# A change to a kernel

A Trainium2 kernel in raw Bass for eight cores. Each change is traced through the code before it is run; then its result is given, and at the end why.

## The inputs

From the reference program:

~~~python
kernel_name = 'mk_seq_postln_d1_jaxref_1024_c28d5e'
def setup_inputs(seed: int = 0):
    np.random.seed(seed)
    _w = jnp.asarray
    def _L0_attn_setup():
        import jax, jax.numpy as jnp
        import numpy as np
        DIM = 1024
        B, S = (4, 4096)
        key = jax.random.key(seed)
        ks = jax.random.split(key, 8)
        scale = 1.0 / np.sqrt(DIM)
        x = jax.random.normal(ks[0], (B, S, DIM), dtype=jnp.float32)
        Wk = jax.random.normal(ks[1], (DIM, DIM), dtype=jnp.float32) * scale
        Wv = jax.random.normal(ks[2], (DIM, DIM), dtype=jnp.float32) * scale
        Wr = jax.random.normal(ks[3], (DIM, DIM), dtype=jnp.float32) * scale
        Wo = jax.random.normal(ks[4], (DIM, DIM), dtype=jnp.float32) * scale
        time_decay = jax.random.normal(ks[5], (DIM,), dtype=jnp.float32) * 0.01 - 5.0
        time_first = jax.random.normal(ks[6], (DIM,), dtype=jnp.float32) * 0.01
        return {'x': x, 'Wk': Wk, 'Wv': Wv, 'Wr': Wr, 'Wo': Wo, 'time_decay': time_decay, 'time_first': time_first}
    _L0_attn_in = _L0_attn_setup()
    def _L0_ffn_setup():
        import jax, jax.numpy as jnp
        import numpy as np
        IN_F = 1024
        OUT_F = 1024
        N_EXPERTS = 8
        TOP_K = 2
        key = jax.random.key(seed)
        ks = jax.random.split(key, 5)
        scale_in = 1.0 / np.sqrt(IN_F)
        x = jax.random.normal(ks[0], (4, 2048, IN_F), dtype=jnp.float32)
        W_experts = jax.random.uniform(ks[1], (N_EXPERTS, OUT_F, IN_F), jnp.float32, -scale_in, scale_in)
        b_experts = jax.random.uniform(ks[2], (N_EXPERTS, OUT_F), jnp.float32, -scale_in, scale_in)
        W_router = jax.random.uniform(ks[3], (N_EXPERTS, IN_F), jnp.float32, -scale_in, scale_in)
        b_router = jax.random.uniform(ks[4], (N_EXPERTS,), jnp.float32, -scale_in, scale_in)
        return {'x': x, 'W_experts': W_experts, 'b_experts': b_experts, 'W_router': W_router, 'b_router': b_router}
    _L0_ffn_in = _L0_ffn_setup()
    _d = {
        "L0_attn_x": _L0_attn_in["x"],
        "L0_attn_Wk": _L0_attn_in["Wk"],
        "L0_attn_Wv": _L0_attn_in["Wv"],
        "L0_attn_Wr": _L0_attn_in["Wr"],
        "L0_attn_Wo": _L0_attn_in["Wo"],
        "L0_attn_time_decay": _L0_attn_in["time_decay"],
        "L0_attn_time_first": _L0_attn_in["time_first"],
        "L0_ffn_W_experts": _L0_ffn_in["W_experts"],
        "L0_ffn_b_experts": _L0_ffn_in["b_experts"],
        "L0_ffn_W_router": _L0_ffn_in["W_router"],
        "L0_ffn_b_router": _L0_ffn_in["b_router"],
    }
    _x0 = _d["L0_attn_x"]
    _d["L0_attn_x"] = jax.random.normal(jax.random.fold_in(jax.random.key(seed), 1), (8, 2048, 1024), dtype=_x0.dtype)
    del _x0
    return _d
~~~

## The kernel

This version passes the check below. Parts that the changes do not touch are left out, as marked.

~~~python
import numpy as np
import concourse.bass as bass
import concourse.mybir as mybir
from concourse.bass_utils import run_bass_kernel_spmd
from contextlib import ExitStack
F32 = mybir.dt.float32
BF16 = mybir.dt.bfloat16
I32 = mybir.dt.int32
AF = mybir.ActivationFunctionType
ALU = mybir.AluOpType
AX = mybir.AxisListType
T = 2048
D = 1024
DC = 8
NE = 8
NCH = 4
TT = 16
GT = (8, 4, 4)
G0 = (0, 8, 12)
EARLY = 9
NT = 39
REACH = (23, 31, NT)
TD = 11
TL = 4
PT = (29, 31, 33, 35, 37)
EPS = 1e-5
W0 = 16512
SEQ = [(c, ec) for c in (0, 1) for ec in range(DC)] + [(2, ec) for ec in range(5)]
# ... lines 29 to 31 left out
POS = {unit: u for u, unit in enumerate(SEQ)}
def build_nc():
    nc = bass.Bass("TRN2", target_bir_lowering=False)
    xh = nc.dram_tensor("xh", [NCH, 4, 128, 1024], F32, kind="ExternalInput").ap()
    xt = nc.dram_tensor("xt", [T, D], F32, kind="ExternalInput").ap()
    wp = nc.dram_tensor("wp", [DC, 3, 128, 1024], F32, kind="ExternalInput").ap()
    wo = nc.dram_tensor("wo", [D, D], F32, kind="ExternalInput").ap()
    we = nc.dram_tensor("we", [NE, D, D], F32, kind="ExternalInput").ap()
    wrt = nc.dram_tensor("wrt", [128, DC * NE], F32, kind="ExternalInput").ap()
    brt = nc.dram_tensor("brt", [128, NE], F32, kind="ExternalInput").ap()
    bex = nc.dram_tensor("bex", [NE, D], F32, kind="ExternalInput").ap()
    td = nc.dram_tensor("td", [128, DC], F32, kind="ExternalInput").ap()
    tf = nc.dram_tensor("tf", [128, DC], F32, kind="ExternalInput").ap()
    out = nc.dram_tensor("out", [T, D], F32, kind="ExternalOutput").ap()
    xs_d = nc.dram_tensor("xs_d", [NT * 128, D], BF16).ap()
    ys_d = nc.dram_tensor("ys_d", [NT * 128, D], BF16).ap()
    with ExitStack() as outer:
        def osb(name, shape, dt=F32, st=outer):
            return st.enter_context(nc.sbuf_tensor(name, shape, dt))
        def sem(name):
            return outer.enter_context(nc.semaphore(name))
# ... lines 53 to 55 left out
        W = [osb(f"W{dc}", [128, NE * 1024], BF16) for dc in range(DC)]
# ... lines 57 to 62 left out
        brt_sb = osb("brt_sb", [128, NE])
# ... lines 64 to 69 left out
        eidx = osb("eidx", [128, NE])
        kthr = osb("kthr", [128, 32])
        jidx = osb("jidx", [128, NT])
        seg = [osb(f"seg{n}", [128, 8 * n], BF16) for n in (8, 4)]
        seg.append(seg[1])
        bns = osb("bns", [128, 24])
        mv1, mv2 = osb("mv1", [128, 2 * TT]), osb("mv2", [128, 2 * TT])
        rs1 = osb("rs1", [128, TT])
# ... lines 78 to 83 left out
        lg = [osb(f"lg{g}", [128, 8 * GT[g]]) for g in range(3)]
        oh = [osb(f"oh{g}", [128, 16 * GT[g]]) for g in range(3)]
        rca, rcb = osb("rca", [128, 64]), osb("rcb", [128, 64])
        rcc = osb("rcc", [128, 128])
        rcd = osb("rcd", [128, 32])
        selb = osb("selb", [128, 64], BF16)
        incb = osb("incb", [128, 64], BF16)
        mx1, mx2 = osb("mx1", [128, TT]), osb("mx2", [128, TT])
# ... lines 92 to 99 left out
        slot = osb("slot", [128, 2 * TT], I32)
        gate = osb("gate", [128, 2 * TT])
        den = osb("den", [128, TT])
        gd = [osb(f"gd{g}", [128, 8 * GT[g]], BF16) for g in range(3)]
        with ExitStack() as ph0:
            iota_c = osb("iota_c", [128, 128], I32, ph0)
            cmpA = osb("cmpA", [128, 32 * 8], BF16, ph0)
# ... lines 107 to 114 left out
        ph1.close()
        xsT = [osb(f"xsT{i}", [128, 1024], BF16) for i in range(4)]
        yb = [osb(f"yb{i}", [128, 1024], BF16) for i in range(2)]
        g1b = [osb(f"g1b{i}", [128, 1024], BF16) for i in range(2)]
        g2b = [osb(f"g2b{i}", [128, 1024], BF16) for i in range(2)]
        rows = [osb(f"rows{i}", [128, 1024], BF16) for i in range(2)]
        bexb = osb("bexb", [NE, D], BF16)
        gT = osb("gT", [NE, 1024], BF16)
        with ExitStack() as ph2:
            cmpB = osb("cmpB", [128, 30 * 32], BF16, ph2)
        z = [osb(f"z{i}", [128, 1024]) for i in range(3)]
        psR = outer.enter_context(nc.psum_tensor("psR", [128, 512], F32))
        psY = outer.enter_context(nc.psum_tensor("psY", [128, 1024], F32))
        with ExitStack() as q1:
            psT = q1.enter_context(nc.psum_tensor("psT", [128, 1024], BF16))
        psB = outer.enter_context(nc.psum_tensor("psB", [128, 512], F32))
        with ExitStack() as q2:
            psP = [q2.enter_context(nc.psum_tensor(f"psP{i}", [128, 512], F32)) for i in range(4)]
        pr = [outer.enter_context(nc.psum_tensor(f"pr{i}", [128, 1024], F32)) for i in range(2)]
        ring = [psY] + pr
# ... lines 135 to 142 left out
        d_sc = [sem(f"d_sc{g}") for g in range(3)]
        d_xs = [sem(f"d_xs{i}") for i in range(4)]
        d_ys = [sem(f"d_ys{i}") for i in range(2)]
        d_g1 = [sem(f"d_g1_{i}") for i in range(2)]
        d_g2 = [sem(f"d_g2_{i}") for i in range(2)]
        d_rows = [sem(f"d_rows{i}") for i in range(2)]
        pe_xt, xt_ev = sem("pe_xt"), sem("xt_ev")
        d_gt = [sem(f"d_gt{i}") for i in range(TL)]
# ... lines 151 to 157 left out
        dve_step, act_step = sem("dve_step"), sem("act_step")
        pe_y, y_done, ln_done, x1_done = sem("pe_y"), sem("y_done"), sem("ln_done"), sem("x1_done")
        pe_tp, x1T_ev, pe_rt = sem("pe_tp"), sem("x1T_ev"), sem("pe_rt")
        sel_done, pe_rank, slot_done, te_done = sem("sel_done"), sem("pe_rank"), sem("slot_done"), sem("te_done")
        dl_done, ex_done, gate_done = sem("dl_done"), sem("ex_done"), sem("gate_done")
        pe_fm, yb_ev = sem("pe_fm"), sem("yb_ev")
        pe_gt, gT_ev, pe_bia, bia_done = sem("pe_gt"), sem("gT_ev"), sem("pe_bia"), sem("bia_done")
        dg_done, pe_sum = sem("dg_done"), sem("pe_sum")
        z1_done, z_done, ln2_done, o_done = sem("z1_done"), sem("z_done"), sem("ln2_done"), sem("o_done")
        def xcol(c, dc):
            o = 7 * 1024 + dc % 2 * 512
            return W[c % 2 * 4 + dc // 2][:, o:o + 512]
        def turned(j):
            return len([i for i in range(j % 4, j + 1, 4) if i not in PT])
        def fbuf(j):
            return pr[j % 2] if j < 8 else ring[(j - 8) % 3]
        def wcol(ec, kind, dc):
            n = ec * 3 + kind
            o = (4 + n // 8) * 1024 + dc * 128
            return W[n % 8][:, o:o + 128]
# ... lines 178 to 182 left out
        def _(g):
# ... lines 184 to 255 left out
            for grp in (1, 2):
                g.wait_ge(slot_done, grp + 1)
                g.wait_ge(x1_done, G0[grp] + GT[grp])
                scatter(range(G0[grp], G0[grp] + GT[grp]), d_sc[grp])
                if grp == 1:
                    g.wait_ge(pe_rt, TT)
                    g.dma_start(out=bexb[:], in_=bex[:, :]).then_inc(d_bex, 16)
            def gather(t, k, dst, s):
                rows = REACH[(t >= 8) + (t >= 12)] * 128
                g.indirect_dma_start(
                    out=dst[:], out_offset=None, in_=ys_d[0:rows, :],
                    in_offset=bass.IndirectOffsetOnAxis(ap=slot[:, k * TT + t:k * TT + t + 1], axis=0)
                ).then_inc(s, 16)
            def stored(grp):
                for i in range(2):
                    g.wait_ge(d_ys[i], 16 * len(range(i, REACH[grp], 2)))
            stored(0)
            for t in range(TD + 1):
                if t == G0[1]:
                    stored(1)
                if t >= 2:
                    g.wait_ge(z_done, t - 1)
                gather(t, 0, g1b[t % 2], d_g1[t % 2])
                gather(t, 1, g2b[t % 2], d_g2[t % 2])
            stored(2)
            for t in range(TT - TL, TT):
                gather(t, 0, gt[t - TT + TL][0], d_gt[t - TT + TL])
                gather(t, 1, gt[t - TT + TL][1], d_gt[t - TT + TL])
        @block.tensor
        def _(t):
            te_reg = t.alloc_register("te_reg")
            def unit(u):
                c, ec = SEQ[u]
                for kind in range(3):
                    done = (pe_v, pe_k, pe_r)[kind]
                    n = 3 * u + kind
                    if c == 0:
                        t.wait_ge(d_w[ec * 3 + kind], 16)
                    if c and ec == 0 and kind == 0:
                        t.wait_ge(d_x[c], 64)
                    if n >= 4:
                        t.wait_ge((v_ev, kv_done, th_ev)[(n - 4) % 3], (n - 4) // 3 + 1)
                    for dc in range(DC):
                        if n == 0 and dc % 2 == 0:
                            t.wait_ge(d_x0[dc // 2], 16)
                        ins = t.matmul(psP[n % 4][:, :], wcol(ec, kind, dc), xcol(c, dc),
                                       start=(dc == 0), stop=(dc == DC - 1))
                    ins.then_inc(done, 1)
            def omm(i):
                c = i // 4
                ps = psY if i < 12 else ring[(i - 12) % 3]
                if i == 0:
                    t.wait_ge(d_wo, 16)
                if i == 13:
                    t.wait_ge(v_ev, 32)
                    t.wait_ge(kv_done, 32)
                    t.wait_ge(th_ev, 32)
                if 1 <= i <= 12:
                    t.wait_ge(y_done, i)
                if i == 15:
                    t.wait_ge(y_done, 13)
                for dc in range(DC):
                    t.wait_ge(attn_done, POS[c, dc] + 1)
                    for h in range(2):
                        ins = t.matmul(ps[:, h * 512:(h + 1) * 512],
                                       X1[:, i * 1024 + dc * 128:i * 1024 + (dc + 1) * 128],
                                       wob[:, dc * 1024 + h * 512:dc * 1024 + (h + 1) * 512],
                                       start=(dc == 0), stop=(dc == DC - 1))
                ins.then_inc(pe_y, 1)
            def otr(i):
                t.wait_ge(x1_done, i + 1)
                if i == 0:
                    t.wait_ge(consts_done, 1)
                else:
                    t.wait_ge(x1T_ev, i)
                for dc in range(DC):
                    ins = t.transpose(psT[:, dc * 128:(dc + 1) * 128],
                                      X1[:, i * 1024 + dc * 128:i * 1024 + (dc + 1) * 128], ident[:])
                ins.then_inc(pe_tp, 1)
            def ort(i):
                t.wait_ge(x1T_ev, i + 1)
                if i == 0:
                    t.wait_ge(d_wrt, 16)
                if i == 8:
                    t.wait_ge(slot_done, 1)
                if i == 12:
                    t.wait_ge(sel_done, 2)
                for dc in range(DC):
                    ins = t.matmul(psR[:, i * 8:(i + 1) * 8], x1T[:, dc * 128:(dc + 1) * 128],
                                   wrt_sb[:, dc * 8:(dc + 1) * 8], start=(dc == 0), stop=(dc == DC - 1))
                ins.then_inc(pe_rt, 1)
            def rank(grp):
                nt = GT[grp]
                n, o = nt * 8, 128
                t.wait_ge(sel_done, grp + 1)
                if grp:
                    t.wait_ge(slot_done, grp)
                ps = psY if grp else psR
                if grp == 1:
                    t.wait_ge(y_done, TT)
                t.matmul(ps[:, o:o + n], low_q[:], selb[:, 0:n], start=True, stop=False)
                t.matmul(ps[:, o:o + n], sum_q[:], incb[:, 0:n], start=False, stop=True)
                t.matmul(ps[:, 256:264], sum_q[:], bass.AP(incb, nt - 1, [[64, 128], [nt, 8]]),
                         start=True, stop=True).then_inc(pe_rank, 1)
            def fmm(j):
# ... lines 361 to 368 left out
                if j in PT:
                    t.wait_ge(xt_ev, PT.index(j) + 1)
                else:
                    t.wait_ge(d_xs[j % 4], 16 * turned(j))
                if j < 2:
                    t.wait_ge(y_done, 14 + j)
                elif j < 8:
                    t.wait_ge(yb_ev, j - 1)
                elif j == 8:
# ... lines 378 to 397 left out
            def xtr(m):
# ... lines 399 to 403 left out
                for dc in range(DC):
                    ins = t.transpose(psT[:, dc * 128:(dc + 1) * 128], rows[m % 2][:, dc * 128:(dc + 1) * 128],
                                      ident[:])
                ins.then_inc(pe_xt, 1)
            def gtr(b):
                t.wait_ge(gate_done, (1, 3)[b])
                if b == 0:
                    t.wait_ge(x1T_ev, TT)
                else:
                    t.wait_ge(bia_done, 8)
                for k in range(8):
                    i = b * 8 + k
                    grp = (i >= 8) + (i >= 12)
                    nt = GT[grp]
                    src = bass.AP(gd[grp], i - G0[grp], [[8 * nt, 128], [nt, 8]])
                    ins = t.transpose(psT[0:8, k * 128:(k + 1) * 128], src, ident[:])
                ins.then_inc(pe_gt, 1)
            def bias(i):
                t.wait_ge(gT_ev, i // 8 + 1)
                if i == 0:
                    t.wait_ge(d_bex, 16)
                    t.wait_ge(slot_done, 3)
                else:
                    t.wait_ge(bia_done, i)
                for h, ps in ((0, psB), (1, psR)):
                    ins = t.matmul(ps[:, :], gT[:, i % 8 * 128:(i % 8 + 1) * 128], bexb[:, h * 512:(h + 1) * 512],
                                   start=True, stop=True)
                ins.then_inc(pe_bia, 1)
            def total(i):
                n = i - TD
                t.wait_ge(bia_done, TT)
                if n < 3:
                    t.wait_ge(yb_ev, NT - 2 + n)
                else:
                    t.wait_ge(o_done, i - 2)
                for h in range(2):
                    hs = slice(h * 512, (h + 1) * 512)
                    t.matmul(fbuf(NT + n)[:, hs], ident[:], X1[:, i * 1024 + h * 512:i * 1024 + (h + 1) * 512],
                             start=True, stop=False)
            def add(i):
                n = i - TD
                t.wait_ge(dg_done, n + 1)
                if i == TD:
                    t.wait_ge(d_g1[i % 2], 16 * (i // 2 + 1))
                    t.wait_ge(d_g2[i % 2], 16 * (i // 2 + 1))
                    got = (g1b[i % 2], g2b[i % 2])
                else:
                    t.wait_ge(d_gt[i - TT + TL], 32)
                    got = gt[i - TT + TL]
                for k in range(2):
                    for h in range(2):
                        hs = slice(h * 512, (h + 1) * 512)
                        ins = t.matmul(fbuf(NT + n)[:, hs], dcol_of(i, k), got[k][:, hs], start=False, stop=(k == 1))
                ins.then_inc(pe_sum, 1)
            for u in range(24):
                unit(u)
                if u >= 8 and u % 2:
                    i = u // 2 - 4
                    if i >= 2:
                        ort(i - 2)
                    if i:
                        otr(i - 1)
                    omm(i)
            unit(24)
            ort(6)
            otr(7)
# ... lines 470 to 473 left out
            omm(8)
            unit(28)
            rank(0)
            omm(9)
            unit(29)
            otr(8)
            omm(10)
            unit(30)
            ort(8)
            otr(9)
            omm(11)
            unit(31)
            ort(9)
            otr(10)
            omm(12)
            ort(10)
            otr(11)
            omm(13)
            ort(11)
            otr(12)
            omm(14)
            omm(15)
            ort(12)
            otr(13)
            for j in range(NT):
                fmm(j)
                if j == 0:
                    rank(1)
                if j == 3:
                    rank(2)
                if j == 5:
                    gtr(0)
                if 10 <= j < 18:
                    bias(j - 10)
                if j == 18:
                    gtr(1)
                if 19 <= j < 27:
                    bias(j - 11)
                if j + 2 in PT:
                    xtr(PT.index(j + 2))
            for i in range(TD, TD + 3):
                total(i)
            add(TD)
            for k in range(36):
                t.matmul(psB[:, :], ident[:], X1[:, TD * 1024:TD * 1024 + 512], start=True, stop=True)
            for i in range(TD + 1, TD + 3):
                add(i)
            for i in range(TD + 3, TT):
                total(i)
                add(i)
        @block.vector
        def _(v):
            nstep = 0
            def step(ins):
                nonlocal nstep
                nstep += 1
                ins.then_inc(dve_step, 1)
                v.wait_ge(dve_step, nstep)
            def ts(o, i, s1, op0, s2=None, op1=None):
                if op1 is None:
                    return v.tensor_scalar(out=o, in0=i, scalar1=s1, scalar2=None, op0=op0)
                return v.tensor_scalar(out=o, in0=i, scalar1=s1, scalar2=s2, op0=op0, op1=op1)
            def tt(o, a, b, op):
                return v.tensor_tensor(out=o, in0=a, in1=b, op=op)
            def unit(u):
                c, ec = SEQ[u]
                b = u % 2
                v.wait_ge(v_ev, u + 1)
                v.wait_ge(pe_k, u + 1)
                if u:
                    v.wait_ge(attn_done, u)
                tt(kv[:], psP[(3 * u + 1) % 4][:, :], vb[b][:], ALU.mult).then_inc(kv_done, 1)
                if c == 0:
                    v.memset(st[:, 0:1], 0.0)
                else:
                    v.tensor_copy(out=st[:, 0:1], in_=carry[:, ec:ec + 1])
                v.wait_ge(kv_done, u + 1)
                step(v.tensor_tensor_scan(out=st[:, 1:513], data0=bass.AP(dcol, ec, [[DC, 128], [0, 512]]),
                                          data1=kv[:], initial=0.0 if c == 0 else carry[:, ec:ec + 1],
                                          op0=ALU.mult, op1=ALU.add))
                if c < NCH - 1:
                    v.tensor_copy(out=carry[:, ec:ec + 1], in_=st[:, 512:513])
                step(v.scalar_tensor_tensor(out=kv[:], in0=kv[:], scalar=eucol[:, ec:ec + 1],
                                            in1=st[:, 0:512], op0=ALU.mult, op1=ALU.add))
                v.wait_ge(th_ev, u + 1)
                v.scalar_tensor_tensor(
                    out=bass.AP(X1, c * 4096 + ec * 128, [[TT * 1024, 128], [1024, 4], [1, 128]]),
                    in0=th[b][:].rearrange("p (i t) -> p i t", i=4), scalar=1.0,
                    in1=kv[:].rearrange("p (i t) -> p i t", i=4),
                    op0=ALU.add, op1=ALU.mult).then_inc(attn_done, 1)
            def moments(src, k, mv, neg, done):
                b = k % 2
                v.bn_stats(out=bns[:, b * 12:b * 12 + 6], in_=src[:, 0:512])
                step(v.bn_stats(out=bns[:, b * 12 + 6:b * 12 + 12], in_=src[:, 512:1024]))
                step(v.bn_aggr(out=mv[:, 2 * k:2 * k + 2], in_=bns[:, b * 12:b * 12 + 12]))
                ts(neg[:, k:k + 1], mv[:, 2 * k:2 * k + 1], -1.0, ALU.mult).then_inc(done, 1)
            def norm(i):
                ps = psY if i < 12 else ring[(i - 12) % 3]
                y = xr[i % 3]
                v.wait_ge(pe_y, i + 1)
                v.wait_ge(d_xr[i % 3], 16 * (i // 3 + 1))
                tt(y[:], ps[:, :], y[:], ALU.add).then_inc(y_done, 1)
                v.wait_ge(y_done, i + 1)
                moments(y, i, mv1, neg1, ln_done)
            def views(grp):
                nt = GT[grp]
                def et(buf, o=0):
                    return bass.AP(buf, o, [[buf.shape[1], 128], [nt, 8], [1, nt]])
# ... lines 582 to 585 left out
                def per_exp(buf, o=0):
                    return bass.AP(buf, o, [[buf.shape[1], 128], [1, 8], [0, nt]])
# ... lines 588 to 597 left out
            def top2(grp):
                nt, et, te_, per_tile, per_exp = views(grp)
                t0 = G0[grp]
                own = slice(t0, t0 + nt)
                n = nt * 8
                o = oh[grp]
                v.wait_ge(pe_rt, t0 + nt)
                step(tt(et(lg[grp]), bass.AP(psR, t0 * 8, [[512, 128], [1, 8], [8, nt]]), per_exp(brt_sb), ALU.add))
                for k, src, m in ((0, lg[grp], mx1), (1, rcb, mx2)):
                    if k:
                        step(v.scalar_tensor_tensor(out=rcb[:, 0:n], in0=o[:, 0:n], scalar=-1e30,
                                                    in1=lg[grp][:, 0:n], op0=ALU.mult, op1=ALU.add))
                    step(v.reduce_max(out=m[:, own], in_=te_(src), axis=AX.X))
                    step(tt(et(rca), et(src), per_tile(m), ALU.is_equal))
                    step(tt(et(rca), et(rca), per_exp(eidx), ALU.mult))
                    step(v.tensor_reduce(out=rf[:, own], in_=te_(rca), axis=AX.X, op=ALU.min))
                    step(tt(et(o, k * n), et(rca), per_tile(rf), ALU.is_equal))
                step(tt(selb[:, 0:n], o[:, 0:n], o[:, n:2 * n], ALU.add))
                v.tensor_tensor_scan(out=incb[:, 0:n], data0=seg[grp][:, 0:n], data1=selb[:, 0:n],
                                     initial=0.0, op0=ALU.mult, op1=ALU.add).then_inc(sel_done, 1)
            def slots(grp):
                nt, et, te_, per_tile, per_exp = views(grp)
                n = nt * 8
                here = slice(grp * 8, grp * 8 + 8)
                new = slice(8 + grp * 8, 16 + grp * 8)
                v.wait_ge(pe_rank, grp + 1)
                ps = psY if grp else psR
                rk = bass.AP(ps, 128, [[ps.shape[1], 128], [nt, 8], [1, nt]])
                if grp == 0:
                    v.wait_ge(attn_done, 29)
                    cmp3 = cmpA[:, 0:256].rearrange("p (e k) -> p e k", e=8)
                    step(tt(cmp3, bass.AP(psR, 256, [[512, 128], [1, 8], [0, 32]]),
                            bass.AP(kthr, 0, [[32, 128], [0, 8], [1, 32]]), ALU.is_ge))
                    step(v.reduce_sum(out=nfull[:], in_=cmp3[:, :, 0:16], axis=AX.X))
                    step(v.reduce_sum(out=ceil[:, 0:8], in_=cmp3[:, :, 16:32], axis=AX.X))
                    v.tensor_copy(out=segs[:, 0:8], in_=nfull[:])
                    step(tt(segs[:, 8:16], ceil[:, 0:8], nfull[:], ALU.subtract))
                    step(v.tensor_tensor_scan(out=cend[:, 0:16], data0=one32[:, 0:16], data1=segs[:, 0:16],
                                              initial=0.0, op0=ALU.mult, op1=ALU.add))
                    step(tt(cbeg[:, 0:16], cend[:, 0:16], segs[:, 0:16], ALU.subtract))
                    step(tt(tsm[:], cbeg[:, 8:16], nfull[:], ALU.subtract))
                    step(tt(delt[:, 0:8], tsm[:], cbeg[:, 0:8], ALU.subtract))
                    step(tt(et(rcb), rk, per_exp(nfull), ALU.is_ge))
                    step(tt(et(rcb), et(rcb), per_exp(delt), ALU.mult))
                    step(tt(et(rca), rk, per_exp(cbeg), ALU.add))
                    step(tt(rca[:, 0:n], rca[:, 0:n], rcb[:, 0:n], ALU.add))
                else:
                    last = slice(grp * 8 - 8, grp * 8)
                    step(tt(cnts[:, here], ps[:, 256:264], cnts[:, last], ALU.add))
                    cmp3 = cmpB[:, 0:128].rearrange("p (e k) -> p e k", e=8)
                    step(tt(cmp3, bass.AP(cnts, grp * 8, [[3 * NE, 128], [1, 8], [0, 16]]),
                            bass.AP(kthr, 16, [[32, 128], [0, 8], [1, 16]]), ALU.is_ge))
                    step(v.reduce_sum(out=ceil[:, here], in_=cmp3, axis=AX.X))
                    step(tt(segs[:, new], ceil[:, here], ceil[:, last], ALU.subtract))
                    step(v.tensor_tensor_scan(out=cend[:, new], data0=one32[:, 0:8], data1=segs[:, new],
                                              initial=cend[:, 7 + grp * 8:8 + grp * 8], op0=ALU.mult, op1=ALU.add))
                    step(tt(cbeg[:, new], cend[:, new], segs[:, new], ALU.subtract))
                    step(tt(delt[:, here], cbeg[:, new], ceil[:, last], ALU.subtract))
                    step(tt(delt[:, here], delt[:, here], tsm[:], ALU.subtract))
                    if grp == 2:
                        step(tt(delt[:, here], delt[:, here], delt[:, last], ALU.subtract))
                    step(tt(et(rcd), rk, per_exp(cnts, grp * 8 - 8), ALU.add))
                    step(tt(et(rca), et(rcd), per_exp(tsm), ALU.add))
                    for b in range(grp):
                        step(tt(et(rcb), et(rcd), per_exp(ceil, b * 8), ALU.is_ge))
                        step(tt(et(rcb), et(rcb), per_exp(delt, b * 8 + 8), ALU.mult))
                        step(tt(rca[:, 0:n], rca[:, 0:n], rcb[:, 0:n], ALU.add))
                both = pairs(grp, rca)
                if grp == 0:
                    v.tensor_copy(out=cnts[:, 0:8], in_=psR[:, 256:264])
                ts(bass.AP(slot, G0[grp], [[2 * TT, 128], [TT, 2], [1, nt]]), both, 128.0,
                   ALU.mult).then_inc(slot_done, 1)
# ... lines 670 to 682 left out
            def below(grp):
                nt, et, te_, per_tile, per_exp = views(grp)
                tt(et(rca), et(lg[grp]), per_tile(mx1), ALU.subtract).then_inc(dl_done, 1)
# ... lines 686 to 696 left out
            def bias(i):
                v.wait_ge(pe_bia, i + 1)
                if i in G0:
                    grp = G0.index(i)
                    v.wait_ge(d_sc[grp], 32 * GT[grp])
                for h, ps in ((0, psB), (1, psR)):
                    o = i * 1024 + h * 512
                    ins = tt(X1[:, o:o + 512], ps[:, :], X1[:, o:o + 512], ALU.add)
                ins.then_inc(bia_done, 1)
            def combine(i):
                zi = z[i % 3]
                if i >= 3:
                    v.wait_ge(d_out[i % 3], 16 * (i // 3))
                if i == 0:
                    v.wait_ge(bia_done, TT)
                v.wait_ge(d_g1[i % 2], 16 * (i // 2 + 1))
                v.scalar_tensor_tensor(out=zi[:], in0=g1b[i % 2][:], scalar=gate[:, i:i + 1],
                                       in1=X1[:, i * 1024:(i + 1) * 1024],
                                       op0=ALU.mult, op1=ALU.add).then_inc(z1_done, 1)
                v.wait_ge(z1_done, i + 1)
                v.wait_ge(d_g2[i % 2], 16 * (i // 2 + 1))
                v.scalar_tensor_tensor(out=zi[:], in0=g2b[i % 2][:], scalar=gate[:, TT + i:TT + i + 1], in1=zi[:],
                                       op0=ALU.mult, op1=ALU.add).then_inc(z_done, 1)
                v.wait_ge(z_done, i + 1)
                moments(zi, i, mv2, neg2, ln2_done)
            def diagonals(i):
# ... lines 723 to 725 left out
            v.memset(sum_q[:], 1.0 / 128)
            v.memset(one32[:], 1.0)
            v.memset(eps[:], EPS)
            v.memset(seg[0][:], 1.0)
            v.memset(seg[1][:], 1.0)
            v.memset(W[7][:, 3 * 1024:4 * 1024], 0.0).then_inc(zero_done, 1)
            step(v.memset(carry[:], 0.0))
            v.memset(bass.AP(seg[0], 0, [[64, 128], [8, 8]]), 0.0)
            v.memset(bass.AP(seg[1], 0, [[32, 128], [4, 8]]), 0.0)
            v.wait_ge(iota_done, 1)
            ts(kthr[:, 16:32], kthr[:, 16:32], 1.0 / 128, ALU.add)
            ts(ident[:], iota_c[:], 0.0, ALU.is_equal)
            ts(low_q[:], iota_c[:], 0.0, ALU.is_le, -1.0 / 128, ALU.mult).then_inc(consts_done, 1)
            v.wait_ge(decay_done, 1)
            for u in range(32):
                if u == POS[3, 0]:
                    v.wait_ge(d_small, 48)
                unit(u)
                if 8 <= u < 24 and u % 2:
                    norm(u // 2 - 4)
                if u == 26:
                    top2(0)
                if 27 <= u < 31:
                    norm(u - 19)
                if u == 28:
                    slots(0)
                    experts(0, EARLY, 8)
                    below(0)
                if u == 30:
                    gates(0)
            norm(12)
            norm(13)
            top2(1)
            norm(14)
            norm(15)
            slots(1)
            top2(2)
# ... lines 763 to 778 left out
        def _(s):
            nstep = 0
            def step(ins):
                nonlocal nstep
                nstep += 1
                ins.then_inc(act_step, 1)
                s.wait_ge(act_step, nstep)
# ... lines 786 to 792 left out
            def vcopy(u):
                s.wait_ge(pe_v, u + 1)
                if u >= 2:
                    s.wait_ge(kv_done, u - 1)
                s.activation(out=vb[u % 2][:], in_=psP[3 * u % 4][:, :], func=AF.Copy,
                             scale=0.5).then_inc(v_ev, 1)
            def rgate(u):
                s.wait_ge(pe_r, u + 1)
                if u >= 2:
                    s.wait_ge(attn_done, u - 1)
                s.activation(out=th[u % 2][:], in_=psP[(3 * u + 2) % 4][:, :], func=AF.Tanh,
                             scale=0.5).then_inc(th_ev, 1)
# ... lines 805 to 808 left out
            def apply(i):
                s.wait_ge(ln_done, i + 1)
                scale_shift(i, mv1, neg1, rs1, nm1, 0)
                s.activation(out=X1[:, i * 1024:(i + 1) * 1024], in_=xr[i % 3][:], func=AF.Identity,
                             scale=rs1[:, i:i + 1], bias=nm1[:, i:i + 1]).then_inc(x1_done, 1)
                if i + 3 < TT:
                    s.wait_ge(x1_done, i + 1)
                    s.dma_start(out=xr[i % 3][:], in_=xt[(i + 3) * 128:(i + 4) * 128, :]).then_inc(d_xr[i % 3], 16)
            def x1t(i):
                s.wait_ge(pe_tp, i + 1)
                if i:
                    s.wait_ge(pe_rt, i)
                s.copy(out=x1T[:], in_=psT[:, :]).then_inc(x1T_ev, 1)
            def ysb(j):
                s.wait_ge(pe_fm, j + 1)
                if j == 0:
                    s.wait_ge(x1_done, TT)
                if j >= 2:
                    s.wait_ge(d_ys[j % 2], 16 * (j // 2))
                s.copy(out=yb[j % 2][:], in_=fbuf(j)[:, :]).then_inc(yb_ev, 1)
# ... lines 829 to 840 left out
            def xtc(m):
                j = PT[m]
                s.wait_ge(pe_xt, m + 1)
                s.wait_ge(pe_fm, j - 3)
                s.copy(out=xsT[j % 4][:], in_=psT[:, :]).then_inc(xt_ev, 1)
            def ex(grp):
                n = GT[grp] * 8
                s.wait_ge(dl_done, grp + 1)
                s.activation(out=rcb[:, 0:n], in_=rca[:, 0:n], func=AF.Exp).then_inc(ex_done, 1)
            def gtc(b):
                s.wait_ge(pe_gt, b + 1)
                s.copy(out=gT[:], in_=psT[0:8, :]).then_inc(gT_ev, 1)
            def applied(i):
                s.preload_act_table_set("natural_log_exp_and_others")
                apply(i)
                s.preload_act_table_set("exp_and_others")
            for u in range(32):
                vcopy(u)
                if 12 <= u <= 24 and u % 2 == 0:
                    x1t(u // 2 - 6)
                if 10 <= u <= 24 and u % 2 == 0:
                    applied(u // 2 - 5)
                if u == 25:
                    x1t(7)
                if u >= 30:
                    x1t(u - 22)
                if u >= 28:
                    applied(u - 20)
                if u == 30:
                    ex(0)
                rgate(u)
            s.preload_act_table_set("natural_log_exp_and_others")
            x1t(10)
            apply(12)
            x1t(11)
            apply(13)
            x1t(12)
            x1t(13)
            apply(14)
            apply(15)
            x1t(14)
            x1t(15)
            nf = 0
            for j in range(NT):
                ysb(j)
                if j in (6, 7):
                    ex(j - 5)
                if j in (5, 18):
                    gtc((j - 5) // 13)
                if j + 2 in PT:
                    xtc(PT.index(j + 2))
                if j in (27, 29, 30, 31, 33, 34, 35, 37, 38):
                    final(nf)
                    nf += 1
            for i in range(nf, TT):
# ... lines 896 to 940 left out
_NC_CACHE = None
def kernel(L0_attn_x, L0_attn_Wk, L0_attn_Wv, L0_attn_Wr, L0_attn_Wo,
# ... lines 943 to 945 left out
    B = L0_attn_x.shape[0]
# ... lines 947 to 968 left out
    if _NC_CACHE is None:
        _NC_CACHE = build_nc()
# ... lines 971 to 974 left out
~~~

## The check

Each version is built for the chip and then run in the instruction-level simulator with its race detector on. The run must end, and the outputs must be finite and agree with the reference within bounds. A version can fail by a data race, a semaphore race, a deadlock, NaN or inf, wrong values, a read of memory that it has not written, or a refusal by the build. The simulator fills memory that was never written with NaN and refuses most reads of bytes that still belong to an earlier tile.

## Change 1, to the kernel above

~~~diff
--- before.py
+++ after.py
@@ -70,8 +70,7 @@
         eidx = osb("eidx", [128, NE])
         kthr = osb("kthr", [128, 32])
         jidx = osb("jidx", [128, NT])
-        seg = [osb(f"seg{n}", [128, 8 * n], BF16) for n in (8, 4)]
-        seg.append(seg[1])
+        seg = [osb(f"seg{g}", [128, 8 * GT[g]], BF16) for g in range(3)]
         bns = osb("bns", [128, 24])
         mv1, mv2 = osb("mv1", [128, 2 * TT]), osb("mv2", [128, 2 * TT])
         rs1 = osb("rs1", [128, TT])
@@ -115,11 +114,16 @@
         ph1.close()
         xsT = [osb(f"xsT{i}", [128, 1024], BF16) for i in range(4)]
         yb = [osb(f"yb{i}", [128, 1024], BF16) for i in range(2)]
-        g1b = [osb(f"g1b{i}", [128, 1024], BF16) for i in range(2)]
-        g2b = [osb(f"g2b{i}", [128, 1024], BF16) for i in range(2)]
+        with ExitStack() as ph3:
+            bexb = osb("bexb", [NE, D], BF16, ph3)
+            gT = osb("gT", [NE, 1024], BF16, ph3)
+        g1b, g2b = [], []
+        for i in range(3):
+            g1b.append(osb(f"g1b{i}", [128, 1024], BF16))
+            g2b.append(osb(f"g2b{i}", [128, 1024], BF16))
+        g1b.append(g1b.pop(0))
+        g2b.append(g2b.pop(0))
         rows = [osb(f"rows{i}", [128, 1024], BF16) for i in range(2)]
-        bexb = osb("bexb", [NE, D], BF16)
-        gT = osb("gT", [NE, 1024], BF16)
         with ExitStack() as ph2:
             cmpB = osb("cmpB", [128, 30 * 32], BF16, ph2)
         z = [osb(f"z{i}", [128, 1024]) for i in range(3)]
@@ -143,8 +147,9 @@
         d_sc = [sem(f"d_sc{g}") for g in range(3)]
         d_xs = [sem(f"d_xs{i}") for i in range(4)]
         d_ys = [sem(f"d_ys{i}") for i in range(2)]
-        d_g1 = [sem(f"d_g1_{i}") for i in range(2)]
-        d_g2 = [sem(f"d_g2_{i}") for i in range(2)]
+        d_g1 = [sem(f"d_g1_{i}") for i in range(3)]
+        d_g2 = [sem(f"d_g2_{i}") for i in range(3)]
+        d_g12 = sem("d_g12")
         d_rows = [sem(f"d_rows{i}") for i in range(2)]
         pe_xt, xt_ev = sem("pe_xt"), sem("xt_ev")
         d_gt = [sem(f"d_gt{i}") for i in range(TL)]
@@ -158,6 +163,7 @@
         dve_step, act_step = sem("dve_step"), sem("act_step")
         pe_y, y_done, ln_done, x1_done = sem("pe_y"), sem("y_done"), sem("ln_done"), sem("x1_done")
         pe_tp, x1T_ev, pe_rt = sem("pe_tp"), sem("x1T_ev"), sem("pe_rt")
+        lg_done = sem("lg_done")
         sel_done, pe_rank, slot_done, te_done = sem("sel_done"), sem("pe_rank"), sem("slot_done"), sem("te_done")
         dl_done, ex_done, gate_done = sem("dl_done"), sem("ex_done"), sem("gate_done")
         pe_fm, yb_ev = sem("pe_fm"), sem("yb_ev")
@@ -169,6 +175,10 @@
             return W[c % 2 * 4 + dc // 2][:, o:o + 512]
         def turned(j):
             return len([i for i in range(j % 4, j + 1, 4) if i not in PT])
+        def group(i):
+            return (i >= G0[1]) + (i >= G0[2])
+        def obuf(i):
+            return psY if i < 11 else pr[i % 2]
         def fbuf(j):
             return pr[j % 2] if j < 8 else ring[(j - 8) % 3]
         def wcol(ec, kind, dc):
@@ -261,9 +271,8 @@
                     g.wait_ge(pe_rt, TT)
                     g.dma_start(out=bexb[:], in_=bex[:, :]).then_inc(d_bex, 16)
             def gather(t, k, dst, s):
-                rows = REACH[(t >= 8) + (t >= 12)] * 128
                 g.indirect_dma_start(
-                    out=dst[:], out_offset=None, in_=ys_d[0:rows, :],
+                    out=dst[:], out_offset=None, in_=ys_d[0:REACH[group(t)] * 128, :],
                     in_offset=bass.IndirectOffsetOnAxis(ap=slot[:, k * TT + t:k * TT + t + 1], axis=0)
                 ).then_inc(s, 16)
             def stored(grp):
@@ -273,10 +282,15 @@
             for t in range(TD + 1):
                 if t == G0[1]:
                     stored(1)
-                if t >= 2:
-                    g.wait_ge(z_done, t - 1)
-                gather(t, 0, g1b[t % 2], d_g1[t % 2])
-                gather(t, 1, g2b[t % 2], d_g2[t % 2])
+                if t == 2:
+                    g.wait_ge(bia_done, TT)
+                if t >= 3:
+                    g.wait_ge(z_done, t - 2)
+                gather(t, 0, g1b[t % 3], d_g1[t % 3])
+                gather(t, 1, g2b[t % 3], d_g2[t % 3])
+            g.wait_ge(pe_xt, len(PT))
+            gather(TD + 1, 0, rows[0], d_g12)
+            gather(TD + 1, 1, rows[1], d_g12)
             stored(2)
             for t in range(TT - TL, TT):
                 gather(t, 0, gt[t - TT + TL][0], d_gt[t - TT + TL])
@@ -303,17 +317,17 @@
                     ins.then_inc(done, 1)
             def omm(i):
                 c = i // 4
-                ps = psY if i < 12 else ring[(i - 12) % 3]
+                ps = obuf(i)
                 if i == 0:
                     t.wait_ge(d_wo, 16)
-                if i == 13:
+                if i == 11:
                     t.wait_ge(v_ev, 32)
                     t.wait_ge(kv_done, 32)
                     t.wait_ge(th_ev, 32)
-                if 1 <= i <= 12:
+                if 1 <= i <= 10:
                     t.wait_ge(y_done, i)
-                if i == 15:
-                    t.wait_ge(y_done, 13)
+                if i >= 13:
+                    t.wait_ge(y_done, i - 1)
                 for dc in range(DC):
                     t.wait_ge(attn_done, POS[c, dc] + 1)
                     for h in range(2):
@@ -338,8 +352,8 @@
                     t.wait_ge(d_wrt, 16)
                 if i == 8:
                     t.wait_ge(slot_done, 1)
-                if i == 12:
-                    t.wait_ge(sel_done, 2)
+                if i == G0[2]:
+                    t.wait_ge(lg_done, 2)
                 for dc in range(DC):
                     ins = t.matmul(psR[:, i * 8:(i + 1) * 8], x1T[:, dc * 128:(dc + 1) * 128],
                                    wrt_sb[:, dc * 8:(dc + 1) * 8], start=(dc == 0), stop=(dc == DC - 1))
@@ -352,7 +366,7 @@
                     t.wait_ge(slot_done, grp)
                 ps = psY if grp else psR
                 if grp == 1:
-                    t.wait_ge(y_done, TT)
+                    t.wait_ge(y_done, 11)
                 t.matmul(ps[:, o:o + n], low_q[:], selb[:, 0:n], start=True, stop=False)
                 t.matmul(ps[:, o:o + n], sum_q[:], incb[:, 0:n], start=False, stop=True)
                 t.matmul(ps[:, 256:264], sum_q[:], bass.AP(incb, nt - 1, [[64, 128], [nt, 8]]),
@@ -371,7 +385,7 @@
                 else:
                     t.wait_ge(d_xs[j % 4], 16 * turned(j))
                 if j < 2:
-                    t.wait_ge(y_done, 14 + j)
+                    t.wait_ge(y_done, 15 + j)
                 elif j < 8:
                     t.wait_ge(yb_ev, j - 1)
                 elif j == 8:
@@ -413,7 +427,7 @@
                     t.wait_ge(bia_done, 8)
                 for k in range(8):
                     i = b * 8 + k
-                    grp = (i >= 8) + (i >= 12)
+                    grp = group(i)
                     nt = GT[grp]
                     src = bass.AP(gd[grp], i - G0[grp], [[8 * nt, 128], [nt, 8]])
                     ins = t.transpose(psT[0:8, k * 128:(k + 1) * 128], src, ident[:])
@@ -444,9 +458,12 @@
                 n = i - TD
                 t.wait_ge(dg_done, n + 1)
                 if i == TD:
-                    t.wait_ge(d_g1[i % 2], 16 * (i // 2 + 1))
-                    t.wait_ge(d_g2[i % 2], 16 * (i // 2 + 1))
-                    got = (g1b[i % 2], g2b[i % 2])
+                    t.wait_ge(d_g1[i % 3], 16 * (i // 3 + 1))
+                    t.wait_ge(d_g2[i % 3], 16 * (i // 3 + 1))
+                    got = (g1b[i % 3], g2b[i % 3])
+                elif i == TD + 1:
+                    t.wait_ge(d_g12, 32)
+                    got = rows
                 else:
                     t.wait_ge(d_gt[i - TT + TL], 32)
                     got = gt[i - TT + TL]
@@ -457,12 +474,21 @@
                 ins.then_inc(pe_sum, 1)
             for u in range(24):
                 unit(u)
-                if u >= 8 and u % 2:
-                    i = u // 2 - 4
+                if u in (10, 12, 14, 16):
+                    i = u // 2 - 5
                     if i >= 2:
                         ort(i - 2)
                     if i:
                         otr(i - 1)
+                    omm(i)
+                if u == 17:
+                    ort(2)
+                    omm(4)
+                    otr(3)
+                if u in (19, 21, 23):
+                    i = u // 2 - 4
+                    ort(i - 2)
+                    otr(i - 1)
                     omm(i)
             unit(24)
             ort(6)
@@ -474,16 +500,16 @@
             omm(8)
             unit(28)
             rank(0)
-            omm(9)
             unit(29)
             otr(8)
-            omm(10)
+            omm(9)
             unit(30)
             ort(8)
+            unit(31)
             otr(9)
+            omm(10)
+            ort(9)
             omm(11)
-            unit(31)
-            ort(9)
             otr(10)
             omm(12)
             ort(10)
@@ -492,9 +518,9 @@
             ort(11)
             otr(12)
             omm(14)
-            omm(15)
             ort(12)
             otr(13)
+            omm(15)
             for j in range(NT):
                 fmm(j)
                 if j == 0:
@@ -503,21 +529,21 @@
                     rank(2)
                 if j == 5:
                     gtr(0)
-                if 10 <= j < 18:
-                    bias(j - 10)
-                if j == 18:
+                if 7 <= j < 15:
+                    bias(j - 7)
+                if j == 15:
                     gtr(1)
-                if 19 <= j < 27:
-                    bias(j - 11)
+                if 16 <= j < 24:
+                    bias(j - 8)
                 if j + 2 in PT:
                     xtr(PT.index(j + 2))
             for i in range(TD, TD + 3):
                 total(i)
             add(TD)
-            for k in range(36):
+            add(TD + 1)
+            for k in range(28):
                 t.matmul(psB[:, :], ident[:], X1[:, TD * 1024:TD * 1024 + 512], start=True, stop=True)
-            for i in range(TD + 1, TD + 3):
-                add(i)
+            add(TD + 2)
             for i in range(TD + 3, TT):
                 total(i)
                 add(i)
@@ -568,7 +594,7 @@
                 step(v.bn_aggr(out=mv[:, 2 * k:2 * k + 2], in_=bns[:, b * 12:b * 12 + 12]))
                 ts(neg[:, k:k + 1], mv[:, 2 * k:2 * k + 1], -1.0, ALU.mult).then_inc(done, 1)
             def norm(i):
-                ps = psY if i < 12 else ring[(i - 12) % 3]
+                ps = obuf(i)
                 y = xr[i % 3]
                 v.wait_ge(pe_y, i + 1)
                 v.wait_ge(d_xr[i % 3], 16 * (i // 3 + 1))
@@ -602,7 +628,9 @@
                 n = nt * 8
                 o = oh[grp]
                 v.wait_ge(pe_rt, t0 + nt)
-                step(tt(et(lg[grp]), bass.AP(psR, t0 * 8, [[512, 128], [1, 8], [8, nt]]), per_exp(brt_sb), ALU.add))
+                tt(et(lg[grp]), bass.AP(psR, t0 * 8, [[512, 128], [1, 8], [8, nt]]), per_exp(brt_sb),
+                   ALU.add).then_inc(lg_done, 1)
+                v.wait_ge(lg_done, grp + 1)
                 for k, src, m in ((0, lg[grp], mx1), (1, rcb, mx2)):
                     if k:
                         step(v.scalar_tensor_tensor(out=rcb[:, 0:n], in0=o[:, 0:n], scalar=-1e30,
@@ -709,13 +737,13 @@
                     v.wait_ge(d_out[i % 3], 16 * (i // 3))
                 if i == 0:
                     v.wait_ge(bia_done, TT)
-                v.wait_ge(d_g1[i % 2], 16 * (i // 2 + 1))
-                v.scalar_tensor_tensor(out=zi[:], in0=g1b[i % 2][:], scalar=gate[:, i:i + 1],
+                v.wait_ge(d_g1[i % 3], 16 * (i // 3 + 1))
+                v.scalar_tensor_tensor(out=zi[:], in0=g1b[i % 3][:], scalar=gate[:, i:i + 1],
                                        in1=X1[:, i * 1024:(i + 1) * 1024],
                                        op0=ALU.mult, op1=ALU.add).then_inc(z1_done, 1)
                 v.wait_ge(z1_done, i + 1)
-                v.wait_ge(d_g2[i % 2], 16 * (i // 2 + 1))
-                v.scalar_tensor_tensor(out=zi[:], in0=g2b[i % 2][:], scalar=gate[:, TT + i:TT + i + 1], in1=zi[:],
+                v.wait_ge(d_g2[i % 3], 16 * (i // 3 + 1))
+                v.scalar_tensor_tensor(out=zi[:], in0=g2b[i % 3][:], scalar=gate[:, TT + i:TT + i + 1], in1=zi[:],
                                        op0=ALU.mult, op1=ALU.add).then_inc(z_done, 1)
                 v.wait_ge(z_done, i + 1)
                 moments(zi, i, mv2, neg2, ln2_done)
@@ -726,12 +754,12 @@
             v.memset(sum_q[:], 1.0 / 128)
             v.memset(one32[:], 1.0)
             v.memset(eps[:], EPS)
-            v.memset(seg[0][:], 1.0)
-            v.memset(seg[1][:], 1.0)
+            for g in range(3):
+                v.memset(seg[g][:], 1.0)
             v.memset(W[7][:, 3 * 1024:4 * 1024], 0.0).then_inc(zero_done, 1)
             step(v.memset(carry[:], 0.0))
-            v.memset(bass.AP(seg[0], 0, [[64, 128], [8, 8]]), 0.0)
-            v.memset(bass.AP(seg[1], 0, [[32, 128], [4, 8]]), 0.0)
+            for g in range(3):
+                v.memset(bass.AP(seg[g], 0, [[8 * GT[g], 128], [GT[g], 8]]), 0.0)
             v.wait_ge(iota_done, 1)
             ts(kthr[:, 16:32], kthr[:, 16:32], 1.0 / 128, ALU.add)
             ts(ident[:], iota_c[:], 0.0, ALU.is_equal)
@@ -741,22 +769,25 @@
                 if u == POS[3, 0]:
                     v.wait_ge(d_small, 48)
                 unit(u)
-                if 8 <= u < 24 and u % 2:
+                if u in (10, 12, 14, 16):
+                    norm(u // 2 - 5)
+                if u in (17, 19, 21, 23):
                     norm(u // 2 - 4)
                 if u == 26:
                     top2(0)
-                if 27 <= u < 31:
-                    norm(u - 19)
+                if u == 27:
+                    norm(8)
                 if u == 28:
                     slots(0)
+                if u == 29:
+                    norm(9)
                     experts(0, EARLY, 8)
                     below(0)
                 if u == 30:
                     gates(0)
-            norm(12)
-            norm(13)
+            for i in range(10, 15):
+                norm(i)
             top2(1)
-            norm(14)
             norm(15)
             slots(1)
             top2(2)
@@ -856,26 +887,28 @@
                 s.preload_act_table_set("exp_and_others")
             for u in range(32):
                 vcopy(u)
-                if 12 <= u <= 24 and u % 2 == 0:
+                if u in (13, 15, 17):
                     x1t(u // 2 - 6)
-                if 10 <= u <= 24 and u % 2 == 0:
+                if u in (18, 20, 22, 24):
+                    x1t(u // 2 - 6)
+                if u in (11, 13, 15, 17):
+                    applied(u // 2 - 5)
+                if u in (18, 20, 22, 24):
                     applied(u // 2 - 5)
                 if u == 25:
                     x1t(7)
-                if u >= 30:
-                    x1t(u - 22)
-                if u >= 28:
-                    applied(u - 20)
+                if u == 30:
+                    x1t(8)
+                if u in (28, 30):
+                    applied(u // 2 - 6)
                 if u == 30:
                     ex(0)
                 rgate(u)
             s.preload_act_table_set("natural_log_exp_and_others")
-            x1t(10)
-            apply(12)
-            x1t(11)
-            apply(13)
-            x1t(12)
-            x1t(13)
+            x1t(9)
+            for i in range(10, 14):
+                apply(i)
+                x1t(i)
             apply(14)
             apply(15)
             x1t(14)
@@ -885,11 +918,11 @@
                 ysb(j)
                 if j in (6, 7):
                     ex(j - 5)
-                if j in (5, 18):
-                    gtc((j - 5) // 13)
+                if j in (5, 15):
+                    gtc((j - 5) // 10)
                 if j + 2 in PT:
                     xtc(PT.index(j + 2))
-                if j in (27, 29, 30, 31, 33, 34, 35, 37, 38):
+                if j in (27, 28, 30, 31, 32, 34, 35, 36, 38):
                     final(nf)
                     nf += 1
             for i in range(nf, TT):
~~~

### Trace

1. The diff in order.
 - `seg`: three buffers, widths 64, 32, 32, replace two plus an alias.
 - SBUF: `bexb` and `gT` move into `ph3`, which closes. `g1b`/`g2b` become three each, and the first of each is rotated to index 2. `rows` stays.
 - Semaphores: three `d_g1`, three `d_g2`, new `d_g12` and `lg_done`.
 - `group`, `obuf`: `psY` for i < 11, then `pr[i % 2]`.
 - Pool queue: a modulo-3 ring, a `bia_done` wait at t=2, and a gather of tile TD+1 into `rows` ahead of `stored(2)`.
 - `omm`, `ort`, `rank`, `fmm`: y_done thresholds, and `lg_done` in place of `sel_done`.
 - `add`: modulo 3, and tile 12 taken from `rows`.
 - PE, DVE and ACT orders for omm/otr/ort/norm/apply/x1t; bias moved to j=7..14 and 16..23; `gtr(1)` and `gtc(1)` at j=15; the `final` list shifted.

2. `seg`. Memsets of 1.0 for g=0,1,2 precede `step(v.memset(carry[:], 0.0))`; the zeroing patterns use strides 8, 4, 4 on rows of 64, 32, 32. Shapes agree with `data0=seg[grp][:, 0:n]`, n = 64, 32, 32. Closed.

3. Do `g1b[2]` and `g2b[2]` share bytes with `bexb` and `gT`? Each is 2048 bytes per partition, and the first-allocated pair follows the closed `ph3`, so after `pop(0)` index 2 is the shared one. First use is t=2, behind `g.wait_ge(bia_done, TT)`. `bia_done` 16 follows `pe_bia` 16, so the last reads of `gT` and `bexb` are complete. The `bexb` load keeps `g.wait_ge(pe_rt, TT)`. Closed by the wait at t=2.

4. Gather ring. For t=3, `z_done` 2 is waited although slot 0 needs only combine(0), which is `z_done` 1: `t - 2` = 1, exact. For t=11 the wait is 9, so combine(8), the last user of slot 2, is done. Counts: tile 11 is the fourth use of slot 2, and `16 * (11 // 3 + 1)` = 64. Combine(9) on slot 0 waits 64, the fourth use. Closed.

5. New gather of tile 12, as printed:
 `g.wait_ge(pe_xt, len(PT))`
 `gather(TD + 1, 0, rows[0], d_g12)`
 `gather(TD + 1, 1, rows[1], d_g12)`
 `stored(2)`
 On the destination: `pe_xt` 5 means the fifth `xtr` has finished reading `rows`, so the overwrite is ordered. On the source: `group(12)` = (12>=8)+(12>=12) = 2, so the view is `ys_d[0:REACH[2]*128]`, 39 tiles. Question: who has waited for stores of tiles 31..38? The last such wait was `stored(1)` at t=8, for `REACH[1]` = 31: 16 stores on `d_ys[0]` and 15 on `d_ys[1]`. `stored(2)`, which asks for 20 and 19, comes after both gathers.

6. Can another wait carry that order? `z_done` 9 means combine(8), whose inputs are gathers of tile 8; these need only the first 31 tiles. `pe_xt` 5 comes from `xtr(4)`, issued when j + 2 = 37, so j = 35, after `fmm(35)` and before `fmm(36)`. At that increment the matmuls of tiles 36, 37 and 38 are not yet issued on PE, so their `yb` copies and their stores cannot be ordered before the gather. The Trainium skill's DMA page says two DMAs are not ordered even on one engine, and that a reader must wait for the writer's completion semaphore. The store code itself is left out, but its increments are what `stored` counts, and no wait on the needed counts precedes the gather.

7. Does tile 12 really hit those tiles? Group 2 starts at tile 12 and may place tokens in segments up to tile 38; each new segment begins after the older ones fill. The gather's source view covers all 39 tiles regardless. So stores into `ys_d` tiles 36..38 and this read may touch the same DRAM, with nothing between them. Values could also be unwritten DRAM in rows that are actually indexed.

8. Does any later line repair it? The loop after `stored(2)` still gathers t=12 into `gt[0]` with `d_gt[0]`, but `add(12)` takes `got = rows` after `d_g12` 32. The late copy is not used, and the early one is.

9. PSUM in omm. omm(11) on `pr[1]`, guarded by the three waits of 32 on the psP evacuators; omm(12) on `pr[0]` follows it on PE. omm(13) waits `y_done` 12, so norm(11) has left `pr[1]`; omm(14) 13, omm(15) 14, each exact. `fmm(0)` waits 15 (norm(14), `pr[0]`) and `fmm(1)` 16. `rank(1)` on `psY` waits 11, since norm(10) is its last reader. Closed.

10. Deadlock in the new order? PE u=17: `ort(2)` needs `x1T_ev` 3 from ACT u=17, needing otr(2) at PE u=16, needing apply(2) at ACT u=15 and norm(2) at DVE u=14: earlier. omm(4) needs norm(3), DVE u=16. omm(9), after unit(29), is met by norm(9) at DVE u=29. `ort(8)` needs x1t(8), after vcopy(30): unit(30) precedes. ex(0) needs below(0) at DVE u=29. `otr(9)` needs apply(9) at ACT u=30, which needs norm(9). Runs through.

11. `lg_done`. top2(1) reads `psR` columns and increments `lg_done` to 2; `ort(12)` waits 2. DVE reaches top2(1) after norm(14), which needs omm(14), issued before `ort(12)`; norm(15) follows top2(1) and omm(15) follows `ort(12)`. No cycle, and the only DVE read of `psR` in top2 is that add.

12. Bias at j=7. bias(0) waits `gT_ev` 1 and `slot_done` 3; `gtr(0)` is at j=5 and `gtc(0)` on ACT after `ysb(5)`. `gtr(1)` waits `bia_done` 8 after bias(7) at j=14. The DVE order around it is left out, and so not judged.

13. Weighing. The ring, the aliasing and the PSUM rotation close on printed waits. The early gather of tile 12 does not: its source spans tiles whose stores are awaited only by the following `stored(2)`, and `fmm(36)` to `fmm(38)` are issued after the increment that releases it. This is an unordered DRAM read against writes on every schedule; stale or NaN rows would be its consequence. The forecast is a data race on `ys_d`.

Verdict before the run: it fails with a data race (chance of passing: 4 in 100).

### Result

The version failed with a data race.

~~~text
RaceCondition: Single-core race (core 0)
READ(ys_d) without proper synchronization with prior op WRITE(ys_d) that updates d_ys0 to 304, but this READ only waited on d_ys0 >= 272. Both are SDMA packets (numbered per (queue, engine) ring, over the whole run, in the order their producers registered them): prior is packets on HWDGE queue of SP (qSPDynamicHW) engines 0,1,2,3,4,5,6,7,8,9,10,11,12,13,14,15 (#82 on engine 0); current is packet #164 on SWDGE queue 0 (qPoolDynamic) engine 13: different DMA queues, and nothing but a waited semaphore orders packets across queues. Remedy: wait the earlier DMA's semaphore before issuing the later  [cut]
Prior Instruction I-6436 :  SP DMACopy out=[dt.bfloat16@ys_d_set+4718592:[[1024, 128], [1, 1024]]] in=[dt.bfloat16@yb0_set:[[1024, 128], [1, 1024]]] queue=qSPDynamicHW mode=Copy oob_is_err=True cce_op=AluOpType.bypass single_packet=False ant_dge_precooked=True  update:S[d_ys0]+=16
Current Instruction I-324 :  PL DMACopy out=[dt.bfloat16@rows1_set:[[1024, 128], [1, 1024]]] in=[dt.bfloat16@ys_d_set:[[1024, 4992], [1, 1024]], dt.int32@slot_set+28:[[32, 128], [1, 1]], R[Pool_last_index]] queue=qPoolDynamic mode=Copy oob_is_err=True cce_op=AluOpType.bypass single_packet=False ant_dge_precooked=False  update:S[d_g12]+=16
~~~

## Trying a fix

Step 5 already found this. The read is the second gather, into `rows[1]` (slot column 28 = 16 + 12); the write, at offset 4718592 = 36 * 128 * 1024, is tile 36's store, the nineteenth on `d_ys[0]`, 304. The read knew only 272, seventeen stores. The remedy is cut.

~~~diff
--- before.py
+++ after.py
@@ -289,9 +289,9 @@
                 gather(t, 0, g1b[t % 3], d_g1[t % 3])
                 gather(t, 1, g2b[t % 3], d_g2[t % 3])
+            stored(2)
             g.wait_ge(pe_xt, len(PT))
             gather(TD + 1, 0, rows[0], d_g12)
             gather(TD + 1, 1, rows[1], d_g12)
-            stored(2)
-            for t in range(TT - TL, TT):
+            for t in range(TD + 2, TT):
                 gather(t, 0, gt[t - TT + TL][0], d_gt[t - TT + TL])
                 gather(t, 1, gt[t - TT + TL][1], d_gt[t - TT + TL])
~~~

`stored(2)` now waits 320 and 304, all 39 stores, before tile 12 is read. No printed store depends on this gather, so no cycle appears. The second gather of tile 12 into `gt[0]`, which `add` no longer awaits, goes too; tiles 13 to 15 keep their counts. The remaining risks are a left-out wait on `d_gt[0]` and a fault in left-out lines that the race hid. Both seem less likely than a pass. Chance of passing: 80 in 100.

The patched version passed the check.

The run confirms that tile 12's read is cured once `stored(2)` precedes both gathers; the patched version was not run on a chip. The order is what a 39-tile source needs. It takes back the early issue of these two gathers ahead of the last stores. `rows` and `d_g12` stay. Cutting the range to `TD + 2` drops a copy that no printed line uses and was not tested alone.

## Why change 1 failed

The rule, in the message and on the Trainium skill's DMA page: only a waited completion semaphore orders DMAs of different queues. Before the change every tile of group 2, tile 12 included, was gathered after `stored(2)`, and tiles up to 11 needed only the shorter views.

A chip could be harmed: tile 12's group may own rows in late tiles, which the gather could fetch before they are stored.

The trace in hindsight. Steps 5 to 7 decided it.

Step 4 is false in "`z_done` 2 is waited": at t=3 `t - 2` is 1, as the same sentence later says.

Step 5 is true of the Pool queue's own waits on `d_ys`, but `stored(1)` is not the bound on ordering: it asks for 256, and the message credits 272. That equals `ysb(34)`'s wait, likely reached through `z_done` 9 at t=11: combine(8) waits for 32 on `d_out[2]`, the output of tile 5, and `final(5)` stands after `ysb(34)` in the ACT loop. The code of `final` and of the output store is left out. Step 6 missed this path: it weighs `z_done` 9 only by combine(8)'s gathered inputs. Its conclusion about tiles 36 to 38 stands.

Steps 6 and 12 lean on left-out lines, the first for the store code, the second for the DVE order around the bias, left unjudged. The patched version keeps the lines of steps 3 and 9 to 12, so its pass settles their doubts in the simulator.

To carry over. When a gather is hoisted above a wait for stores, work out the source range for that tile's group and compare, on each store semaphore, the counts awaited before it, directly or through another engine's waits, with the stores into that range. A wait that frees the destination does not order the source.
